# Rebalancing the mixing branch's k and q phases: qkv evacuation and bias moved to VectorE, gather matmuls split into four parts inside the q tile, stage orders changed

A Trainium2 kernel in raw Bass, reviewed for correctness before it was run.

## The reference

~~~python
import numpy as np
import jax
import jax.numpy as jnp
def _softmax(x, axis=-1):
    return jax.nn.softmax(x, axis=axis)
def _gelu(x):
    return jax.nn.gelu(x, approximate=True)
def _silu(x):
    return jax.nn.silu(x)
def _sigmoid(x):
    return jax.nn.sigmoid(x)
def _layernorm(x, axis=-1, eps=1e-05):
    m = jnp.mean(x, axis=axis, keepdims=True)
    v = jnp.var(x, axis=axis, keepdims=True)
    return (x - m) / jnp.sqrt(v + eps)
def _scatter_add(tgt, idx, src, axis=0):
    return tgt.at[idx].add(src)
def _segment_sum(src, seg, n):
    return jax.ops.segment_sum(src, seg, n)
kernel_name = 'mk_gps_d1_gnn_r32_99d6c5'
def setup_inputs(seed: int=0):
    np.random.seed(seed)
    _w = jnp.asarray
    def _rec_inputs():
        import jax
        import jax.numpy as jnp
        _gk = jax.random.key(seed)
        x = -0.0003713 + 1 * jax.random.normal(jax.random.fold_in(_gk, 1), (3125, 256), jnp.float32)
        _s = jax.random.randint(jax.random.fold_in(_gk, 2), (25000,), 0, 3125, jnp.int32)
        _d = jax.random.randint(jax.random.fold_in(_gk, 3), (25000,), 0, 3125, jnp.int32)
        _loop = jnp.arange(3125, dtype=jnp.int32)
        src = jnp.concatenate([_s, _d, _loop])
        dst = jnp.concatenate([_d, _s, _loop])
        _o = jnp.argsort(dst, stable=True)
        src = src[_o]
        dst = dst[_o]
        return (x, src, dst)
    x, src, dst = _rec_inputs()
    def _L0_gnn_setup():
        import jax, jax.numpy as jnp
        import numpy as np
        N = 50000
        E = 25000
        IN_C = 256
        HEADS = 8
        OUT_C = 32
        key = jax.random.key(seed)
        k1, k2, k3, k4, k5 = jax.random.split(key, 5)
        x = jax.random.normal(k1, (N, IN_C), dtype=jnp.float32)
        edge_index = jax.random.randint(k2, (2, E), 0, N, dtype=jnp.int64)
        lim_W = float(np.sqrt(6.0 / (IN_C + HEADS * OUT_C)))
        lim_a = float(np.sqrt(6.0 / (HEADS + OUT_C)))
        W = jax.random.uniform(k3, (IN_C, HEADS * OUT_C), minval=-lim_W, maxval=lim_W, dtype=jnp.float32)
        a_src = jax.random.uniform(k4, (HEADS, OUT_C), minval=-lim_a, maxval=lim_a, dtype=jnp.float32)
        a_dst = jax.random.uniform(k5, (HEADS, OUT_C), minval=-lim_a, maxval=lim_a, dtype=jnp.float32)
        return {'x': x, 'edge_index': edge_index, 'W': W, 'a_src': a_src, 'a_dst': a_dst}
    _L0_gnn_all = _L0_gnn_setup()
    _L0_gnn_in = {k: v for k, v in _L0_gnn_all.items() if k in ('W', 'a_src', 'a_dst')}
    del _L0_gnn_all
    def _L0_mix_setup():
        import jax, jax.numpy as jnp
        import numpy as np
        A, Bc, Cc = (0.5, 1.0, 1.0)
        H = 8
        EPS = 1e-12
        def _normalize(t):
            n = jnp.linalg.norm(t, axis=-1, keepdims=True)
            return t / jnp.maximum(n, EPS)
        key = jax.random.key(seed)
        ks = jax.random.split(key, 5)
        B, N, C = (8, 64, 256)
        D = C // H
        x = jax.random.normal(ks[0], (B, N, C), dtype=jnp.float32)
        Wqkv = jax.random.normal(ks[1], (3 * H * D, C), dtype=jnp.float32) * 0.02
        bqkv = jnp.zeros((3 * H * D,), dtype=jnp.float32)
        Wproj = jax.random.normal(ks[2], (C, H * D), dtype=jnp.float32) * 0.02
        bproj = jnp.zeros((C,), dtype=jnp.float32)
        temperature = jnp.ones((1, H, 1, 1), dtype=jnp.float32)
        return {'x': x, 'Wqkv': Wqkv, 'bqkv': bqkv, 'Wproj': Wproj, 'bproj': bproj, 'temperature': temperature}
    _L0_mix_all = _L0_mix_setup()
    _L0_mix_in = {k: v for k, v in _L0_mix_all.items() if k in ('Wqkv', 'bqkv', 'Wproj', 'bproj', 'temperature')}
    del _L0_mix_all
    def _L0_ffn_setup():
        import jax, jax.numpy as jnp
        import numpy as np
        C = 256
        HID = 1024
        E = 8
        TEMP = 1.0
        key = jax.random.key(seed)
        ks = jax.random.split(key, 7)
        x = jax.random.normal(ks[0], (8, 512, C), dtype=jnp.float32)
        W1 = jax.random.normal(ks[1], (C, HID), dtype=jnp.float32) * 0.02
        b1 = jnp.zeros((HID,), dtype=jnp.float32)
        Wg = jax.random.normal(ks[2], (HID, E), dtype=jnp.float32) * 0.02
        bg = jnp.zeros((E,), dtype=jnp.float32)
        Wd = jax.random.normal(ks[3], (E, HID, C), dtype=jnp.float32) * 0.02
        bd = jnp.zeros((E, C), dtype=jnp.float32)
        return {'x': x, 'W1': W1, 'b1': b1, 'Wg': Wg, 'bg': bg, 'Wd': Wd, 'bd': bd}
    _L0_ffn_all = _L0_ffn_setup()
    _L0_ffn_in = {k: v for k, v in _L0_ffn_all.items() if k in ('W1', 'b1', 'Wg', 'bg', 'Wd', 'bd')}
    del _L0_ffn_all
    return {'x': x, 'src': src, 'dst': dst, 'L0_gnn_W': _L0_gnn_in['W'], 'L0_gnn_a_src': _L0_gnn_in['a_src'], 'L0_gnn_a_dst': _L0_gnn_in['a_dst'], 'L0_mix_Wqkv': _L0_mix_in['Wqkv'], 'L0_mix_bqkv': _L0_mix_in['bqkv'], 'L0_mix_Wproj': _L0_mix_in['Wproj'], 'L0_mix_bproj': _L0_mix_in['bproj'], 'L0_mix_temperature': _L0_mix_in['temperature'], 'L0_ffn_W1': _L0_ffn_in['W1'], 'L0_ffn_b1': _L0_ffn_in['b1'], 'L0_ffn_Wg': _L0_ffn_in['Wg'], 'L0_ffn_bg': _L0_ffn_in['bg'], 'L0_ffn_Wd': _L0_ffn_in['Wd'], 'L0_ffn_bd': _L0_ffn_in['bd']}
def reference(x, src, dst, L0_gnn_W, L0_gnn_a_src, L0_gnn_a_dst, L0_mix_Wqkv, L0_mix_bqkv, L0_mix_Wproj, L0_mix_bproj, L0_mix_temperature, L0_ffn_W1, L0_ffn_b1, L0_ffn_Wg, L0_ffn_bg, L0_ffn_Wd, L0_ffn_bd):
    import jax
    import jax.numpy as jnp
    def _L0_gnn_ref(x, edge_index, W, a_src, a_dst):
        import jax, jax.numpy as jnp
        import numpy as np
        N = 50000
        E = 25000
        IN_C = 256
        HEADS = 8
        OUT_C = 32
        n = x.shape[0]
        H, D = a_src.shape
        x_proj = (x @ W).reshape(n, H, D)
        alpha_src = jnp.einsum('nhd,hd->nh', x_proj, a_src)
        alpha_dst = jnp.einsum('nhd,hd->nh', x_proj, a_dst)
        row, col = (edge_index[0], edge_index[1])
        e = alpha_src[row] + alpha_dst[col]
        m = jax.ops.segment_max(e, col, num_segments=n)
        m = jnp.where(jnp.isfinite(m), m, 0.0)
        e_exp = jnp.exp(e - m[col])
        s = jax.ops.segment_sum(e_exp, col, num_segments=n)
        att = e_exp / (s[col] + 1e-16)
        out = jax.ops.segment_sum(att[:, :, None] * x_proj[row], col, num_segments=n)
        return out.reshape(n, H * D)
    def _L0_mix_ref(x, Wqkv, bqkv, Wproj, bproj, temperature):
        import jax, jax.numpy as jnp
        import numpy as np
        A, Bc, Cc = (0.5, 1.0, 1.0)
        H = 8
        EPS = 1e-12
        def _normalize(t):
            n = jnp.linalg.norm(t, axis=-1, keepdims=True)
            return t / jnp.maximum(n, EPS)
        B, N, C = x.shape
        D = C // H
        scale = float(D) ** 0.25
        qkv = (x @ Wqkv.T + bqkv).reshape(B, N, 3, H, D)
        qkv = jnp.transpose(qkv, (2, 0, 3, 1, 4))
        q, k, v = (qkv[0], qkv[1], qkv[2])
        q = q * scale
        v1 = jnp.concatenate([jnp.ones((B, H, N, 1), dtype=v.dtype), v], axis=-1)
        qn = _normalize(q) * (scale * temperature)
        kn = _normalize(k) * scale
        vN = v1 / N
        kv_mod = jnp.einsum('bhni,bhnj,bhne->bhije', kn, kn, vN)
        kv = jnp.einsum('bhnd,bhne->bhde', kn, vN)
        vsum = jnp.sum(vN, axis=-2)[:, :, None, :]
        y = A * jnp.einsum('bhni,bhnj,bhije->bhne', qn, qn, kv_mod) + scale ** 2 * Bc * jnp.einsum('bhnd,bhde->bhne', qn, kv) + scale ** 4 * Cc * vsum
        y_norm, y = (y[..., :1], y[..., 1:])
        y = y / y_norm
        out = jnp.transpose(y, (0, 2, 1, 3)).reshape(B, N, H * D)
        return out @ Wproj.T + bproj
    def _L0_ffn_ref(x, W1, b1, Wg, bg, Wd, bd):
        import jax, jax.numpy as jnp
        import numpy as np
        C = 256
        HID = 1024
        E = 8
        TEMP = 1.0
        orig_shape = x.shape
        xf = x.reshape(-1, orig_shape[-1])
        H = jax.nn.gelu(xf @ W1 + b1, approximate=False)
        probs = jax.nn.softmax((H @ Wg + bg) / TEMP, axis=-1)
        assign = jnp.argmax(probs, axis=-1)
        out = jnp.zeros_like(xf)
        for e in range(Wd.shape[0]):
            y = H @ Wd[e] + bd[e]
            sel = (assign == e)[:, None]
            out = out + jnp.where(sel, probs[:, e:e + 1] * y, 0.0)
        return out.reshape(orig_shape)
    edge_index = jnp.stack([src, dst])
    xn = _layernorm(x, axis=-1)
    x = x + _L0_gnn_ref(xn, edge_index, L0_gnn_W, L0_gnn_a_src, L0_gnn_a_dst) + _L0_mix_ref(xn[None], L0_mix_Wqkv, L0_mix_bqkv, L0_mix_Wproj, L0_mix_bproj, L0_mix_temperature)[0]
    x = x + _L0_ffn_ref(_layernorm(x, axis=-1)[None], L0_ffn_W1, L0_ffn_b1, L0_ffn_Wg, L0_ffn_bg, L0_ffn_Wd, L0_ffn_bd)[0]
    return x
_drawn_inputs = setup_inputs
def setup_inputs(seed=0):
    import zlib
    import numpy as np
    out = dict(_drawn_inputs(seed))
    spreads = {'L0_mix_bqkv': (0.0, 0.297),
     'L0_mix_bproj': (0.0, 0.1),
     'L0_mix_temperature': (1.0, 0.6),
     'L0_ffn_b1': (0.0, 0.66),
     'L0_ffn_bg': (0.0, 0.408),
     'L0_ffn_bd': (0.0, 0.613)}
    factors = {'L0_gnn_a_dst': 8.0,
     'L0_mix_Wqkv': 8.0,
     'L0_ffn_W1': 2.911,
     'L0_ffn_Wg': 3.181,
     'L0_ffn_Wd': 3.53}
    for name, (base, spread) in spreads.items():
        noise = np.random.default_rng([zlib.crc32(name.encode()), seed]).standard_normal(out[name].shape)
        drawn = base * np.exp(spread * noise) if base else spread * noise
        out[name] = jnp.asarray(drawn.astype(out[name].dtype))
    for name, factor in factors.items():
        out[name] = (out[name] * factor).astype(out[name].dtype)
    return out
~~~

## The kernel before

This version passed the check below.

Parts that the change does not touch are left out, as marked.

~~~python
import concourse.bass as bass
from concourse import mybir
from contextlib import ExitStack
F32, BF16, I32 = mybir.dt.float32, mybir.dt.bfloat16, mybir.dt.int32
ALU, ACT, AX = mybir.AluOpType, mybir.ActivationFunctionType, mybir.AxisListType
ds = bass.ds
N, C, H, D = 3125, 256, 8, 32
P, T = 125, 25
E = 2 * 25000 + N
EP = 128
ET = -(-E // EP)
SLOTS = 8
SETS = ET // SLOTS
WIN = 80
BETWEEN = range(T, SETS - T)
XW = C + H
ROW = 3 * XW
NACC = N + EP
HID, NE = 1024, 8
ST = (N + NE * 127) // 128
HROW = HID + C
NOBODY = 4096
FD = 17
KW = FD * D
KROW = KW + D + 2
LN_EPS = 1e-5
SCALE = float(D) ** 0.25
PRE = 8
# ... lines 29 to 35 left out
def build(nc, x, src, dst, dst0, W, a_src, WqkvT, bqkv, WprojT, bproj, temp, W1, b1, Wg, bg, Wd, bd, out,
          table, hidden):
    with ExitStack() as ctx:
        def sb(name, shape, dt=F32):
            return ctx.enter_context(nc.sbuf_tensor(name, shape, dt))
        def bank(name):
            return ctx.enter_context(nc.psum_tensor(name, [128, 512], F32))
        def region(*alternatives):
            found, most = [], 0
            for tensors in alternatives:
                with ExitStack() as st:
                    size = 0
                    for name, shape, dt in tensors:
                        found.append(st.enter_context(nc.sbuf_tensor(name, shape, dt)))
# ... lines 50 to 56 left out
        def over(a, parts, off, dims):
            return bass.AP(a.tensor, a.offset + off, [[a.ap[0][0], parts], *dims])
        def at(a, t, lo=0, hi=None):
            hi = a.shape[-1] if hi is None else hi
            return a[:, ds(t, 1), lo:hi].rearrange("p o c -> p (o c)")
# ... lines 62 to 157 left out
        F = [F0h, F1]
        kkx = [kkx0, kkx1]
        hsb = [hs0, hs1, hs2, hs3]
        B = [bank(f"bank{i}") for i in range(8)]
# ... lines 162 to 165 left out
        def sem(name):
            names.append(name)
            return ctx.enter_context(nc.semaphore(name))
# ... lines 169 to 209 left out
        def skewed(e, front, back):
# ... lines 211 to 216 left out
            back(T - 1, 0, T // 2)
        def pipeline(e, count, unroll, *bodies):
            lead = max(l for _, l in bodies)
            def step(n, j, i):
# ... lines 221 to 232 left out
            for n in range(rounds * unroll, count):
                edge(n)
        def beside_q(body):
            first = SETS - T
            def shifted(t, b, i):
# ... lines 238 to 245 left out
        def _(sp):
# ... lines 247 to 257 left out
            sp.dma_start(base_row[:, :], row_bc(dst0, ET, 1)).then_inc(e_in, 16)
            sp.dma_start(WqkvT_sb[:, :, :], WqkvT.rearrange("(k p) n -> p k n", p=128)).then_inc(c_in, 16)
            sp.dma_start(WprojT_sb[:, :, :], WprojT.rearrange("(k p) n -> p k n", p=128)).then_inc(c_in, 16)
            sp.dma_start(bqkv_bc[:, :], row_bc(bqkv, 3 * C, P)).then_inc(c_in, 16)
            sp.dma_start(bproj_bc[:, :], row_bc(bproj, C, P)).then_inc(c_in, 16)
            sp.dma_start(temp_bc[:, :], row_bc(temp, H, P)).then_inc(c_in, 16)
# ... lines 264 to 268 left out
            sp.wait_ge(xb_out, 80)
            sp.wait_ge(k_acc.sem, k_acc.done(T - 1))
            for c in range(5):
                sp.dma_start(mixo[:, 5 * c:5 * c + 5, :],
                             hidden[5 * c * P:5 * (c + 1) * P, HID:HROW].rearrange("(t p) c -> p t c", p=P)).then_inc(xb_in, 16)
            sp.wait_ge(k_mm.sem, k_mm.done(T - 1))
            sp.wait_ge(consts, 1)
            sp.dma_start(Wg_sb[:, :, 0:NE], Wg.rearrange("(k p) e -> p k e", p=128)).then_inc(late_in, 16)
# ... lines 277 to 300 left out
        def _(pool):
# ... lines 302 to 349 left out
            def gather(u, b, i):
                pool.wait_ge(g_mm.sem, g_mm.ago(u, 2))
                gate()
                pool.tensor_copy(iidx[:, b, :], src_sb[:, ds(u * SLOTS, SLOTS)]).then_inc(g_idx.sem, 1)
                pool.wait_ge(g_idx.sem, g_idx.done(u))
                gate()
                for j in range(SLOTS):
                    pool.indirect_dma_start(out=rows[:, b, j, :], out_offset=None, in_=table,
                                            in_offset=bass.IndirectOffsetOnAxis(ap=iidx[:, b, j:j + 1], axis=0)
                                            ).then_inc(rows_in[b], 16)
            pipeline(pool, SETS, 2, (gather, 0))
            def regather(u, b, i):
                pool.wait_ge(r_mm.sem, u * SLOTS + (r_mm.pre - SLOTS))
                gate()
                pool.tensor_copy(iidx[:, b, :], src_sb[:, ds(u * SLOTS, SLOTS)]).then_inc(r_idx.sem, 1)
                pool.wait_ge(r_idx.sem, r_idx.done(u))
                gate()
# ... lines 367 to 371 left out
            with if_spread(pool):
                pool.wait_ge(g_mm.sem, g_mm.done(SETS - 1))
                pipeline(pool, SETS, 2, (regather, 0))
            pool.wait_ge(d_hout.sem, d_hout.done(T - 1))
            pool.wait_ge(x1_out, 16 * T)
            pool.wait_ge(routed, 1)
            def fetch(s, b, i):
# ... lines 379 to 384 left out
                pool.indirect_dma_start(out=hsb[b % 4][:, :], out_offset=None, in_=hidden,
                                        in_offset=bass.IndirectOffsetOnAxis(ap=ix[:, b:b + 1], axis=0),
                                        bounds_check=N - 1, oob_is_err=False).then_inc(hs_in[b % 4], 16)
            def put(s, b, i):
                pool.wait_ge(e_o.sem, e_o.done(s))
                gate()
                pool.indirect_dma_start(out=out, out_offset=bass.IndirectOffsetOnAxis(ap=ix[:, b:b + 1], axis=0),
                                        in_=so[:, b % 2, :], in_offset=None, bounds_check=N - 1,
                                        oob_is_err=False).then_inc(out_done[b % 4], 16)
            pipeline(pool, ST, 8, (fetch, 3), (put, 0))
        @block.scalar
        def _(act):
# ... lines 397 to 400 left out
            def keep(t, b, i):
                act.wait_ge(a_tr.sem, a_tr.done(t))
                act.wait_ge(a_mm.sem, a_mm.ago(t, 2))
                act.wait_ge(a_xnT.sem, a_xnT.ago(t, 2))
                act.activation(xs[:, b, :, :], over(B[2 + b][:, :], 128, 0, [[P, 2], [1, P]]), ACT.Copy).then_inc(a_xs.sem, 1)
            def raw(t, b, i):
                act.wait_ge(a_mm.sem, a_mm.done(t))
                gate()
                act.activation(at(raw_all, t), B[4 + b][0:P, 0:XW], ACT.Copy).then_inc(a_raw.sem, 1)
            skewed(act, keep, raw)
            act.wait_ge(big_v, 4)
            act.activation(raw_all[:, :, C:XW], raw_all[:, :, C:XW], ACT.Exp).then_inc(big_s, 1)
            def part_hi(t, b, i):
                act.wait_ge(a_y.sem, a_y.done(t))
                gate()
                act.activation(at(tb_all, t, 0, C), yw[:, b, :], ACT.Copy).then_inc(a_hi.sem, 1)
            def part_mid(t, b, i):
                act.wait_ge(a_r1.sem, a_r1.done(t))
                gate()
                act.activation(at(tb_all, t, C, 2 * C), y1[:, b, :], ACT.Copy).then_inc(a_mid.sem, 1)
            pipeline(act, T, 4, (part_hi, 1), (part_mid, 0))
            def k_stage(t, b, i):
                act.wait_ge(k_mm.sem, k_mm.ago(t, 2))
                gate()
                act.activation(kxs[:, b, :, :], xnT_all[:, :, ds(t * P, P)], ACT.Copy).then_inc(k_xs.sem, 1)
            def k_evac(t, b, i):
                act.wait_ge(k_mm.sem, k_mm.done(t))
                act.wait_ge(k_ss.sem, k_ss.ago(t, 1))
                act.activation(sq[:, :], B[2][0:P, :], ACT.Square).then_inc(k_sq.sem, 1)
                act.wait_ge(k_acc.sem, k_acc.ago(t, 2))
                act.activation(qkv[:, b, 0:512], B[2][0:P, :], ACT.Copy)
                act.activation(qkv[:, b, 512:768], B[3][0:P, 0:C], ACT.Copy).then_inc(k_qkv.sem, 1)
            def k_norm(t, b, i):
                act.wait_ge(k_mx.sem, k_mx.done(t))
                act.wait_ge(k_rc.sem, k_rc.ago(t, 1))
                act.activation(nrm[:, :], ss2[:, :], ACT.Sqrt).then_inc(k_nrm.sem, 1)
            def k_keep(t, b, i):
                act.wait_ge(k_kn.sem, k_kn.done(t))
                act.wait_ge(k_acc.sem, k_acc.ago(t, 2))
                act.activation(kkx[b][:, :, KW:KW + D], kd[:, :, 0:D], ACT.Copy)
                act.activation(over(kc[:, b, :], P, 0, [[D, H], [1, D]]), kd[:, :, 0:D], ACT.Copy).then_inc(k_kc.sem, 1)
            def k_onehot(u, b, i):
                act.wait_ge(g_mm.sem, g_mm.ago(u, 2))
                act.wait_ge(g_oh.sem, g_oh.ago(u, 1))
                gate()
                act.activation(doff[:, :], dloc_set[:, ds(u * SLOTS, SLOTS)], ACT.Copy).then_inc(g_do.sem, 1)
                act.wait_ge(g_do.sem, g_do.done(u))
                for j in range(SLOTS):
                    ins = act.activation(onehot[:, b, j, 0:WIN], iota_bf[:, 0:WIN], ACT.Abs, bias=doff[:, j:j + 1], scale=-1.0)
                ins.then_inc(g_dist.sem, 1)
                act.wait_ge(g_dist.sem, g_dist.done(u))
                act.activation(onehot[:, b, :, 0:WIN], onehot[:, b, :, 0:WIN], ACT.Relu, bias=1.0, scale=-1.0).then_inc(g_oh.sem, 1)
            act.wait_ge(big_v, 2)
            act.wait_ge(consts, 1)
            act.wait_ge(a_lo.sem, a_lo.done(T - 1))
            act.wait_ge(xb_out, 80)
            act.wait_ge(a_xnT.sem, a_xnT.done(T - 1))
            def clear_sums(t, b, i):
                if isinstance(t, int) and t == 0:
                    act.wait_ge(tab_out, 16 * T)
                    act.activation(wsum[:, :], over(iota_bf[:, :], 128, 0, [[0, NACC]]), ACT.Copy, scale=0.0).then_inc(acc_clear, 1)
            pipeline(act, T, 2, (k_norm, 1), (clear_sums, 1), (k_keep, 1), (k_onehot, 2), (k_evac, 2), (k_stage, 3))
            act.wait_ge(big_v, 7)
            def q_copy(t, b, i):
                act.wait_ge(q_t.sem, q_t.ago(t, 1))
                act.wait_ge(q_qq.sem, q_qq.ago(t * 2, 1))
                gate()
                act.activation(qd[:, :, 0:D], over(at(q_all, t), P, 0, [[D, H], [1, D]]), ACT.Copy)
                act.activation(qd[:, :, D:48], over(at(q_all, t), P, 0, [[D, H], [1, 16]]), ACT.Copy)
                act.activation(qs[:, :], at(q_all, t), ACT.Copy).then_inc(q_qd.sem, 1)
            def q_turned(t, b, i):
                act.wait_ge(q_t.sem, q_t.done(t))
                act.wait_ge(q_p.sem, q_p.ago(t * 2, 3))
                act.wait_ge(q_tq.sem, q_tq.ago(t, 2))
                act.activation(qT[:, b, :, :], over(B[7][:, :], 128, 0, [[P, 2], [1, P]]), ACT.Copy).then_inc(q_qT.sem, 1)
                act.activation(F0[:, b, :, :], over(B[7][:, :], 128, 0, [[P, 2], [1, P]]), ACT.Square).then_inc(q_f0.sem, 1)
            def q_pairs(h):
                def evacuate(t, b, i):
                    act.wait_ge(q_s.sem, q_s.done(t * 8 + h))
                    act.wait_ge(q_p.sem, q_p.ago(t * 2 + h // 4, 2))
                    act.activation(F[h // 4][:, h % 4, :, :], over(B[2 + h % 2][:, :], 128, 0, [[P, 4], [1, P]]),
                                   ACT.Copy).then_inc(q_f.sem, 1)
                return evacuate
            pipeline(act, T, 2, (q_turned, 1), (q_pairs(0), 1), (q_pairs(1), 1), (q_copy, 2),
                     *[(q_pairs(h), 1) for h in range(2, H)])
            act.wait_ge(g_final, 1)
            act.wait_ge(q_mo.sem, q_mo.done(T - 1))
            def c_stage(t, b, i):
                act.wait_ge(c_mm.sem, c_mm.ago(t, 2))
                gate()
                act.activation(c_w[:, b, :], wsum[:, ds(t * P, P)], ACT.Copy)
                act.activation(c_acc[:, b, :, :], acc[:, :, ds(t * P, P)], ACT.Copy).then_inc(c_in1.sem, 1)
            pipeline(act, T, 2, (c_stage, 0))
            act.wait_ge(stats_v, 2)
            act.activation(rstd[:, :], var[:, :], ACT.Sqrt).then_inc(stats_s, 1)
            def d_keep(t, b, i):
                act.wait_ge(d_tr.sem, d_tr.done(t))
                act.wait_ge(d_mm.sem, d_mm.ago(t * 2, 3))
                act.activation(dxs[:, b, :, :], over(B[2][:, :], 128, 0, [[P, 2], [1, P]]), ACT.Copy).then_inc(d_xs.sem, 1)
            def d_gelu(t, b, i):
                act.wait_ge(d_hout.sem, d_hout.ago(t, 2))
# ... lines 502 to 506 left out
            def d_evac(t, b, i):
                act.wait_ge(d_ht.sem, d_ht.done(t * 2 + 1))
                act.wait_ge(d_lm.sem, d_lm.ago(t, 1))
                act.activation(hT[:, 4:8, :], over(B[6][:, :], 128, 0, [[P, 4], [1, P]]), ACT.Copy).then_inc(d_e1.sem, 1)
            def d_partial(t, b, i):
                act.wait_ge(d_lm.sem, d_lm.done(t))
                act.wait_ge(d_ls.sem, d_ls.ago(t, 1))
                act.activation(gl[:, :], B[7][:, 0:P], ACT.Copy).then_inc(d_gl.sem, 1)
            pipeline(act, T, 2, (d_partial, 0), (d_keep, 4), (d_gelu, 3), (d_evac, 2))
            act.wait_ge(r_shifted, 1)
            act.activation(ex[:, :, :], r_a[:, :, :], ACT.Exp).then_inc(big_s, 1)
            def e_evac(s, b, i):
                act.wait_ge(e_tr.sem, e_tr.done(s * 2 + 1))
                act.wait_ge(e_mm.sem, e_mm.ago(s, 2))
                act.activation(hsT[:, b, 1, :], B[5 + 2 * b][:, :], ACT.Copy).then_inc(e_e1.sem, 1)
            pipeline(act, ST, 2, (e_evac, 0))
        @block.vector
        def _(dve):
# ... lines 525 to 587 left out
            def rest(t, b, i):
                dve.wait_ge(a_hi.sem, a_hi.done(t))
                dve.wait_ge(a_lo.sem, a_lo.ago(t, 4))
                dve.tensor_tensor(y1[:, b, :], yw[:, b, :], at(tb_all, t, 0, C), ALU.subtract).then_inc(a_r1.sem, 1)
            def low(t, b, i):
                dve.wait_ge(a_mid.sem, a_mid.done(t))
                dve.tensor_tensor(at(tb_all, t, 2 * C, 3 * C), y1[:, b, :], at(tb_all, t, C, 2 * C),
# ... lines 595 to 598 left out
            dve.tensor_reduce(gatesum[:, :], over(ident[:, :], 128, 0, [[1, NE], [32, 4]]), AX.X, ALU.add)
            def g_onehot(u, b, i):
                dve.wait_ge(g_mm.sem, g_mm.ago(u, 2))
                dve.tensor_tensor(onehot[:, b, :, 0:WIN], over(iota_bf[:, :], 128, 0, [[0, SLOTS], [1, WIN]]),
                                  over(dloc_set[:, ds(u * SLOTS, SLOTS)], 128, 0, [[1, SLOTS], [0, WIN]]),
                                  ALU.is_equal).then_inc(g_oh.sem, 1)
            def g_add(u, b, i):
                first = dve.value_load(base_row[0:1, ds(u * SLOTS, 1)], min_val=0, max_val=N - 1)
                dve.wait_ge(g_mm.sem, g_mm.done(u))
                dve.wait_ge(g_acc.sem, g_acc.ago(u, 1))
                dve.tensor_tensor(acc[:, :, ds(first, WIN)], acc[:, :, ds(first, WIN)],
                                  over(psG[b][:, :], 128, 0, [[EP, 2], [1, WIN]]), ALU.add)
                dve.tensor_tensor(wsum[:, ds(first, WIN)], wsum[:, ds(first, WIN)], psG[b][:, 2 * EP:2 * EP + WIN],
                                  ALU.add).then_inc(g_acc.sem, 1)
            dve.wait_ge(big_p, 2)
            dve.tensor_copy(span_i[:, :], span_all[:, :]).then_inc(big_v, 1)
            dve.wait_ge(c_in, 96)
            dve.wait_ge(xb_out, 80)
            link(dve.tensor_scalar(normfac[:, 0:H], temp_bc[:, :], SCALE, None, ALU.mult))
            link(dve.memset(normfac[:, H:], SCALE))
            dve.wait_ge(a_lo.sem, a_lo.done(T - 1))
            for b in range(2):
                link(dve.memset(kkx[b][:, :, KW + D:KROW], 1.0))
            dve.sem_inc(big_v, 1)
            def clear_sums(t, b, i):
                if isinstance(t, int) and t == 0:
                    dve.wait_ge(tab_out, 16 * T)
                    dve.memset(acc[:, :, :], 0.0).then_inc(acc_clear, 1)
                    dve.wait_ge(acc_clear, 2)
            def k_sums(t, b, i):
                dve.wait_ge(k_sq.sem, k_sq.done(t))
                dve.wait_ge(k_mx.sem, k_mx.ago(t, 1))
                dve.tensor_reduce(ss[:, :], sq[:, :].rearrange("p (a d) -> p a d", d=D), AX.X, ALU.add).then_inc(k_ss.sem, 1)
                dve.wait_ge(k_ss.sem, k_ss.done(t))
                dve.wait_ge(k_nrm.sem, k_nrm.ago(t, 1))
                dve.tensor_tensor(ss2[:, :], ss[:, :], normeps[:, :], ALU.max).then_inc(k_mx.sem, 1)
            def k_features(t, b, i):
                dve.wait_ge(k_nrm.sem, k_nrm.done(t))
                dve.reciprocal(rcp[:, :], nrm[:, :]).then_inc(k_rc.sem, 1)
                dve.wait_ge(k_rc.sem, k_rc.done(t))
                dve.tensor_tensor(rn[:, :], rcp[:, :], normfac[:, :], ALU.mult).then_inc(k_rn.sem, 1)
                dve.wait_ge(k_rn.sem, k_rn.done(t))
                dve.wait_ge(k_qkv.sem, k_qkv.done(t))
                dve.wait_ge(k_kkv.sem, k_kkv.ago(t, 1))
                dve.wait_ge(k_kc.sem, k_kc.ago(t, 1))
                k_rnb = over(rn[:, :], P, H, [[1, H], [0, D]])
                dve.tensor_tensor(kd[:, :, 0:D], over(qkv[:, b, :], P, C, [[D, H], [1, D]]), k_rnb, ALU.mult)
                dve.tensor_tensor(kd[:, :, D:48], over(qkv[:, b, :], P, C, [[D, H], [1, 16]]),
                                  over(rn[:, :], P, H, [[1, H], [0, 16]]), ALU.mult)
                dve.tensor_tensor(over(at(q_all, t), P, 0, [[D, H], [1, D]]),
                                  over(qkv[:, b, :], P, 0, [[D, H], [1, D]]), over(rn[:, :], P, 0, [[1, H], [0, D]]),
                                  ALU.mult).then_inc(k_kn.sem, 1)
                dve.wait_ge(k_kn.sem, k_kn.done(t))
                dve.wait_ge(k_acc.sem, k_acc.ago(t, 2))
                dve.tensor_tensor(over(kkx[b][:, :, :], P, 0, [[KROW, H], [D, FD], [1, D]]),
                                  over(kd[:, :, :], P, 0, [[48, H], [0, FD], [1, D]]),
                                  over(kd[:, :, :], P, 0, [[48, H], [1, FD], [1, D]]), ALU.mult).then_inc(k_kkv.sem, 1)
            pipeline(dve, T, 2, (g_add, 0), (k_sums, 1), (k_features, 1), (clear_sums, 1))
            dve.wait_ge(k_kc.sem, k_kc.done(T - 1))
            for u in BETWEEN:
                g_onehot(u, u % 2, u // 2)
            for g in range(2):
                dve.wait_ge(k_acc.sem, k_acc.done(T - 1))
                accA, accC = B[4 + g], B[6]
                for dd, nd, f in ((0, 1, 0.5 / N), (1, 15, 1.0 / N), (16, 1, 0.5 / N)):
                    srcA = over(accA[:, :], 128, dd * D, [[D, nd], [1, D]]) if dd < 16 else over(accC[:, :], 128, 66 * g, [[D, 1], [1, D]])
                    ins = dve.tensor_scalar(KV[:, g, dd:dd + nd, :], srcA, f, None, ALU.mult)
                ins.then_inc(kx_ready, 1)
                dve.tensor_scalar(KL[:, g, 0, :], accC[:, 66 * g + D:66 * g + 2 * D], SCALE ** 2 / N, None, ALU.mult)
                dve.tensor_scalar(vsum[:, g:g + 1], accC[:, 66 * g + 2 * D:66 * g + 2 * D + 1], SCALE ** 4 / N, None, ALU.mult)
# ... lines 669 to 679 left out
            dve.sem_inc(big_v, 1)
            def q_weigh(t, b, i):
                dve.wait_ge(q_T.sem, q_T.done(t))
                dve.wait_ge(q_nr.sem, q_nr.ago(t, 1))
# ... lines 684 to 686 left out
                ins.then_inc(q_tq.sem, 1)
            def q_features(hf):
                def multiply(t, b, i):
                    dve.wait_ge(q_qd.sem, q_qd.done(t))
# ... lines 691 to 694 left out
                return multiply
            def q_divide(t, b, i):
                dve.wait_ge(q_nr.sem, q_nr.done(t))
                dve.wait_ge(q_rn.sem, q_rn.ago(t, 1))
# ... lines 699 to 704 left out
                dve.wait_ge(q_p.sem, q_p.done(t * 2 + 1))
                dve.wait_ge(q_pm.sem, q_pm.ago(t, 1))
                for g in range(2):
                    ins = dve.scalar_tensor_tensor(yT[:, g, :], psN[b][:, g * P:(g + 1) * P], vsum[:, g:g + 1],
                                                   rnn[:, g, :], ALU.add, ALU.mult)
                ins.then_inc(q_yev.sem, 1)
            def q_residual(t, b, i):
                dve.wait_ge(q_pm.sem, q_pm.done(t))
                dve.tensor_tensor(at(mixo, t), B[7][0:P, 0:C], at(mixo, t), ALU.add).then_inc(q_mo.sem, 1)
            for u in BETWEEN:
                g_add(u, u % 2, u // 2)
            dve.wait_ge(xb_in, 80)
            pipeline(dve, T, 2, (q_weigh, 1), (beside_q(g_onehot), 1), (q_features(0), 2), (q_divide, 1), (q_residual, 0),
                     (q_features(1), 2), (beside_q(g_add), 0))
            def redo_onehot(m, j, i):
                dve.wait_ge(r_mm.sem, r_mm.ago(m, 4))
                dve.tensor_scalar(onehot[:, 0, j, :], iota_bf[:, :], dloc_tile[:, ds(m, 1)], None, ALU.is_equal).then_inc(r_oh.sem, 1)
            def redo_add(m, j, i):
                first = dve.value_load(base_row[0:1, ds(m, 1)], min_val=0, max_val=N - 1)
                dve.wait_ge(r_mm.sem, r_mm.done(m))
                dve.wait_ge(r_acc.sem, r_acc.ago(m, 1))
                dve.tensor_tensor(acc[:, :, ds(first, EP)], acc[:, :, ds(first, EP)],
                                  over(psG[j % 2][:, :], 128, 0, [[EP, 2], [1, EP]]), ALU.add)
                dve.tensor_tensor(wsum[0:32, ds(first, EP)], wsum[0:32, ds(first, EP)], psG[j % 2][0:32, 2 * EP:3 * EP],
                                  ALU.add).then_inc(r_acc.sem, 1)
            dve.wait_ge(g_acc.sem, g_acc.done(SETS - 1))
            with if_spread(dve):
                dve.memset(acc[:, :, :], 0.0)
                dve.memset(wsum[:, :], 0.0).then_inc(big_v, 1)
                dve.wait_ge(big_v, 8)
                pipeline(dve, ET, 4, (redo_onehot, 2), (redo_add, 0))
                dve.wait_ge(r_acc.sem, r_acc.done(ET - 1))
            dve.sem_inc(g_final, 1)
# ... lines 738 to 831 left out
            def e_out(s, b, i):
# ... lines 833 to 838 left out
                dve.scalar_tensor_tensor(so[:, b % 2, :], t1[:, :], order_p[:, ds(s, 1)], hsb[b][:, HID:HROW],
                                         ALU.mult, ALU.add).then_inc(e_o.sem, 1)
            pipeline(dve, ST, 4, (e_evac, 1), (e_out, 0))
        @block.tensor
        def _(pe):
# ... lines 844 to 846 left out
                pe.wait_ge(a_xn.sem, a_xn.done(t))
                pe.wait_ge(a_xs.sem, a_xs.ago(t, 2))
                for k in range(2):
                    ins = pe.transpose(B[2 + b][:, k * P:(k + 1) * P], xn[:, b, 128 * k:128 * k + 128], ident[0:P, 0:P])
                ins.then_inc(a_tr.sem, 1)
            def a_back(t, b, i):
                pe.wait_ge(a_xs.sem, a_xs.done(t))
                pe.wait_ge(a_raw.sem, a_raw.ago(t, 2))
                for k in range(2):
                    ins = pe.matmul(B[4 + b][0:P, 0:XW], xs[:, b, k, :], W_sb[:, k, :], start=(k == 0), stop=(k == 1))
                ins.then_inc(a_mm.sem, 1)
            skewed(pe, a_front, a_back)
            def g_set(u, b, i):
                pe.wait_ge(rows_in[b], i * (16 * SLOTS) + 16 * SLOTS)
                pe.wait_ge(g_oh.sem, g_oh.done(u))
                pe.wait_ge(g_acc.sem, g_acc.ago(u, 2))
                for c in range(2):
                    for j in range(SLOTS):
                        for part in range(3):
                            pe.matmul(psG[b][:, EP * c:EP * c + WIN], rows[:, b, j, part * C + 128 * c:part * C + 128 * c + 128],
                                      onehot[:, b, j, 0:WIN], start=(j == 0 and part == 0), stop=(j == SLOTS - 1 and part == 2))
                for j in range(SLOTS):
                    q = j % 4
                    ins = pe.matmul(psG[b][32 * q:32 * q + 32, 2 * EP:2 * EP + WIN], rows[:, b, j, 3 * C - 8:ROW],
                                    onehot[:, b, j, 0:WIN], start=(j < 4), stop=(j >= 4), skip_group_check=True)
                ins.then_inc(g_mm.sem, 1)
            pe.wait_ge(consts, 1)
            pe.wait_ge(a_raw.sem, a_raw.done(T - 1))
            for bnk in (4, 5, 6):
                pe.matmul(B[bnk][:, :], Mdiag[:, 0, :], over(Mdiag[:, :, :], 128, 0, [[0, 4], [1, 128]]), start=True, stop=True)
            pe.wait_ge(c_in, 96)
            pe.wait_ge(big_v, 6)
            def k_front(t, b, i):
                pe.wait_ge(k_xs.sem, k_xs.done(t))
                pe.wait_ge(k_qkv.sem, k_qkv.ago(t, 1))
                for lo, hi, bank in ((0, 512, B[2]), (512, 768, B[3])):
                    for k in range(2):
                        pe.matmul(bank[0:P, 0:hi - lo], kxs[:, b, k, :], WqkvT_sb[:, k, lo:hi], start=(k == 0), stop=False)
                    ins = pe.matmul(bank[0:P, 0:hi - lo], rones[0:1, :], bqkv_bc[0:1, lo:hi], start=False, stop=True)
                ins.then_inc(k_mm.sem, 1)
            def k_back(t, b, i):
                v = qkv[:, b, 2 * C:3 * C]
                pe.wait_ge(k_kkv.sem, k_kkv.done(t))
                pe.wait_ge(k_kc.sem, k_kc.done(t))
                for g in range(2):
                    for hq in range(4):
                        h = 4 * g + hq
                        pe.matmul(B[4 + g][D * hq:D * hq + D, :], v[:, D * h:D * h + D], kkx[b][:, h, 0:512],
                                  start=False, stop=False, skip_group_check=True)
                for g in range(2):
                    for hq in range(4):
                        h = 4 * g + hq
                        pe.matmul(B[6][D * hq:D * hq + D, 66 * g:66 * g + 65], v[:, D * h:D * h + D],
                                  kkx[b][:, h, 512:577], start=False, stop=False, skip_group_check=True)
                for g in range(2):
                    kn = kc[:, b, 128 * g:128 * g + 128]
                    pe.matmul(B[6][:, 132 + 129 * g:132 + 129 * g + 128], kn, kn, start=False, stop=False, skip_group_check=True)
                    ins = pe.matmul(B[6][:, 132 + 129 * g + 128:132 + 129 * g + 129], kn, kkx[b][:, 0, 576:577],
                                    start=False, stop=False, skip_group_check=True)
                ins.then_inc(k_acc.sem, 1)
            pipeline(pe, T, 2, (k_back, 0), (k_front, 2), (g_set, 1))
            for g in range(2):
                pe.wait_ge(kx_ready, 1 + g)
# ... lines 910 to 913 left out
                u = BETWEEN[g]
                g_set(u, u % 2, u // 2)
            pe.wait_ge(big_v, 7)
            def q_turn(t, b, i):
                pe.wait_ge(q_qd.sem, q_qd.done(t))
                pe.wait_ge(q_mo.sem, q_mo.ago(t, 2))
                pe.wait_ge(q_f0.sem, q_f0.ago(t, 1))
                for g in range(2):
                    ins = pe.transpose(B[7][:, g * P:(g + 1) * P], qs[:, 128 * g:128 * g + 128], ident[0:P, 0:P])
                ins.then_inc(q_t.sem, 1)
            def q_products(t, b, g):
                pe.wait_ge(q_f.sem, q_f.done(t * 8 + 4 * g + 3))
                for G in range(4):
                    for hq in range(4):
                        ins = pe.matmul(psN[b][D * hq:D * hq + D, g * P:(g + 1) * P], Mpair[:, g, G, D * hq:D * hq + D],
                                        F[g][:, hq, G, :], start=False, stop=(G == 3), skip_group_check=True)
                ins.then_inc(q_p.sem, 1)
            def q_tile(t, b, i):
                ps = psN[b]
                def linear():
                    pe.wait_ge(q_f0.sem, q_f0.done(t))
                    pe.wait_ge(q_yev.sem, q_yev.ago(t, 2))
                    pe.wait_ge(q_nn.sem, q_nn.ago(t, 1))
                    for g in range(2):
                        ins = pe.matmul(B[4][:, g * P:(g + 1) * P], Mgram[:, g, :], qT[:, b, g, :], start=True, stop=True)
                    ins.then_inc(q_T.sem, 1)
                    for g in range(2):
                        pe.matmul(ps[:, g * P:(g + 1) * P], Mdiag[:, g, :], F0[:, b, g, :], start=(g == 0), stop=False, skip_group_check=True)
                    for g in range(2):
                        pe.matmul(ps[:, g * P:(g + 1) * P], Mlin[:, g, :], qT[:, b, g, :], start=False, stop=False, skip_group_check=True)
                for h in range(H):
                    if h % 4 == 0:
                        pe.wait_ge(q_qq.sem, q_qq.done(t * 2 + h // 4))
                    pe.wait_ge(q_f.sem, q_f.ago(t * 8 + h, 2))
                    for G in range(4):
                        ins = pe.transpose(B[2 + h % 2][:, G * P:(G + 1) * P], qq[:, h, 128 * G:128 * G + 128], ident[0:P, 0:P])
                    ins.then_inc(q_s.sem, 1)
                    if h == 2:
                        linear()
                    if h == 5:
                        pe.wait_ge(q_tq.sem, q_tq.done(t))
                        pe.matmul(over(B[4][:, :], 128, 2 * P, [[1, 2 * P]]), blockones[:, :], over(TQ[:, :, :], 128, 0, [[1, 2 * P]]),
                                  start=True, stop=True).then_inc(q_nr.sem, 1)
                    if h == 5:
                        q_products(t, b, 0)
            def q_last_products(t, b, i):
                q_products(t, b, 1)
            def q_project(t, b, i):
                pe.wait_ge(q_yev.sem, q_yev.done(t))
                pe.wait_ge(q_mo.sem, q_mo.ago(t, 1))
                for g in range(2):
                    ins = pe.matmul(B[7][0:P, 0:C], yT[:, g, :], WprojT_sb[:, g, :], start=(g == 0), stop=(g == 1))
                ins.then_inc(q_pm.sem, 1)
            pipeline(pe, T, 2, (q_tile, 1), (q_project, 0), (q_last_products, 1), (beside_q(g_set), 0), (q_turn, 2))
            def redo_tile(m, j, i):
                if j % SLOTS == 0:
                    pe.wait_ge(redo_in[j // SLOTS], i * (16 * SLOTS) + 16 * SLOTS)
                pe.wait_ge(r_oh.sem, r_oh.done(m))
                pe.wait_ge(r_acc.sem, r_acc.ago(m, 2))
                for c in range(2):
                    for part in range(3):
                        pe.matmul(psG[j % 2][:, EP * c:EP * c + EP],
                                  rows[:, j // SLOTS, j % SLOTS, part * C + 128 * c:part * C + 128 * c + 128],
                                  onehot[:, 0, j % 4, :], start=(part == 0), stop=(part == 2))
                pe.matmul(psG[j % 2][0:32, 2 * EP:3 * EP], rows[:, j // SLOTS, j % SLOTS, 3 * C - 8:ROW],
                          onehot[:, 0, j % 4, :], start=True, stop=True).then_inc(r_mm.sem, 1)
            with if_spread(pe):
                pipeline(pe, ET, 2 * SLOTS, (redo_tile, 0))
            pe.wait_ge(g_final, 1)
            def c_turn(t, b, i):
                pe.wait_ge(c_in1.sem, c_in1.done(t))
                pe.wait_ge(c_q.sem, c_q.ago(t, 4))
                for g in range(2):
                    pe.transpose(B[2 + b][0:P, 128 * g:128 * g + 128], c_acc[:, b % 2, g, :], ident[:, :])
                pe.matmul(B[2 + b][0:P, C:C + H], c_w[:, b % 2, :], partsum[:, :], start=True, stop=True).then_inc(c_mm.sem, 1)
            pipeline(pe, T, 4, (c_turn, 0))
            pe.wait_ge(late_in, 64)
            pe.wait_ge(c_in, 96)
# ... lines 992 to 1022 left out
            def d_gate_sum(t, b, i):
                pe.wait_ge(d_gl.sem, d_gl.done(t))
                pe.matmul(B[7][0:P, P:P + NE], gl[:, :], gatesum[:, :], start=True, stop=True).then_inc(d_ls.sem, 1)
            pipeline(pe, T, 2, (d_turn, 4), (d_hidden(0), 3), (d_gate_sum, 0), (d_hidden(1), 3), (d_gate, 1), (d_turn_hidden, 2))
            pe.wait_ge(r_chosen, 1)
            pe.matmul(B[2][0:P, 0:T * NE], rtri[:, :], r_a[:, :, :].rearrange("p t e -> p (t e)"), start=True, stop=True)
            pe.matmul(B[3][0:P, 0:T * NE], rones[:, :], r_a[:, :, :].rearrange("p t e -> p (t e)"), start=True, stop=True).then_inc(r_counts, 1)
            pe.wait_ge(r_spread, 1)
            for t in range(T):
# ... lines 1032 to 1053 left out
def kernel(**inputs):
# ... lines 1055 to 1071 left out
    for name, a in laid_out.items():
        a = _np.ascontiguousarray(a)
        arrays[f"in_{name}"] = a
        args.append(nc.dram_tensor(f"in_{name}", a.shape, _mybir.dt.from_np(a.dtype), kind="ExternalInput").ap())
    args.append(nc.dram_tensor("out_0", (N, C), _mybir.dt.float32, kind="ExternalOutput").ap())
    args.append(nc.dram_tensor("table", (N, ROW), _mybir.dt.bfloat16, kind="Internal").ap())
    args.append(nc.dram_tensor("hidden", (N, HROW), _mybir.dt.float32, kind="Internal").ap())
# ... lines 1079 to 1082 left out
~~~

## The change

The change shifts work between engines in the two loops that overlap the mixing branch with the edge gather. In the k phase, VectorE now evacuates the qkv projection and adds the bias from the broadcast `bqkv_bc`, which removes the rank-one bias matmuls. ScalarE squares the finished `qkv` instead of reading PSUM. In the q phase each edge set's matmuls are cut into four parts and placed between the transposes of `q_tile`, with the one-hot built one step earlier and the add moved forward, so that TensorE fills the time it would spend waiting for evacuations.

~~~diff
--- before.py
+++ after.py
@@ -422,16 +422,12 @@
             def k_stage(t, b, i):
                 act.wait_ge(k_mm.sem, k_mm.ago(t, 2))
                 gate()
                 act.activation(kxs[:, b, :, :], xnT_all[:, :, ds(t * P, P)], ACT.Copy).then_inc(k_xs.sem, 1)
-            def k_evac(t, b, i):
-                act.wait_ge(k_mm.sem, k_mm.done(t))
+            def k_norm(t, b, i):
+                act.wait_ge(k_qkv.sem, k_qkv.done(t))
                 act.wait_ge(k_ss.sem, k_ss.ago(t, 1))
-                act.activation(sq[:, :], B[2][0:P, :], ACT.Square).then_inc(k_sq.sem, 1)
-                act.wait_ge(k_acc.sem, k_acc.ago(t, 2))
-                act.activation(qkv[:, b, 0:512], B[2][0:P, :], ACT.Copy)
-                act.activation(qkv[:, b, 512:768], B[3][0:P, 0:C], ACT.Copy).then_inc(k_qkv.sem, 1)
-            def k_norm(t, b, i):
+                act.activation(sq[:, :], qkv[:, b, 0:2 * C], ACT.Square).then_inc(k_sq.sem, 1)
                 act.wait_ge(k_mx.sem, k_mx.done(t))
                 act.wait_ge(k_rc.sem, k_rc.ago(t, 1))
                 act.activation(nrm[:, :], ss2[:, :], ACT.Sqrt).then_inc(k_nrm.sem, 1)
             def k_keep(t, b, i):
@@ -458,9 +454,9 @@
             def clear_sums(t, b, i):
                 if isinstance(t, int) and t == 0:
                     act.wait_ge(tab_out, 16 * T)
                     act.activation(wsum[:, :], over(iota_bf[:, :], 128, 0, [[0, NACC]]), ACT.Copy, scale=0.0).then_inc(acc_clear, 1)
-            pipeline(act, T, 2, (k_norm, 1), (clear_sums, 1), (k_keep, 1), (k_onehot, 2), (k_evac, 2), (k_stage, 3))
+            pipeline(act, T, 2, (k_stage, 3), (k_norm, 1), (clear_sums, 1), (k_keep, 1), (k_onehot, 2))
             act.wait_ge(big_v, 7)
             def q_copy(t, b, i):
                 act.wait_ge(q_t.sem, q_t.ago(t, 1))
                 act.wait_ge(q_qq.sem, q_qq.ago(t * 2, 1))
@@ -624,8 +620,13 @@
                 if isinstance(t, int) and t == 0:
                     dve.wait_ge(tab_out, 16 * T)
                     dve.memset(acc[:, :, :], 0.0).then_inc(acc_clear, 1)
                     dve.wait_ge(acc_clear, 2)
+            def k_bias(t, b, i):
+                dve.wait_ge(k_mm.sem, k_mm.done(t))
+                dve.wait_ge(k_acc.sem, k_acc.ago(t, 2))
+                dve.tensor_tensor(qkv[:, b, 0:512], B[2][0:P, :], bqkv_bc[:, 0:512], ALU.add)
+                dve.tensor_tensor(qkv[:, b, 512:768], B[3][0:P, 0:C], bqkv_bc[:, 512:768], ALU.add).then_inc(k_qkv.sem, 1)
             def k_sums(t, b, i):
                 dve.wait_ge(k_sq.sem, k_sq.done(t))
                 dve.wait_ge(k_mx.sem, k_mx.ago(t, 1))
                 dve.tensor_reduce(ss[:, :], sq[:, :].rearrange("p (a d) -> p a d", d=D), AX.X, ALU.add).then_inc(k_ss.sem, 1)
@@ -637,9 +638,8 @@
                 dve.reciprocal(rcp[:, :], nrm[:, :]).then_inc(k_rc.sem, 1)
                 dve.wait_ge(k_rc.sem, k_rc.done(t))
                 dve.tensor_tensor(rn[:, :], rcp[:, :], normfac[:, :], ALU.mult).then_inc(k_rn.sem, 1)
                 dve.wait_ge(k_rn.sem, k_rn.done(t))
-                dve.wait_ge(k_qkv.sem, k_qkv.done(t))
                 dve.wait_ge(k_kkv.sem, k_kkv.ago(t, 1))
                 dve.wait_ge(k_kc.sem, k_kc.ago(t, 1))
                 k_rnb = over(rn[:, :], P, H, [[1, H], [0, D]])
                 dve.tensor_tensor(kd[:, :, 0:D], over(qkv[:, b, :], P, C, [[D, H], [1, D]]), k_rnb, ALU.mult)
@@ -652,9 +652,9 @@
                 dve.wait_ge(k_acc.sem, k_acc.ago(t, 2))
                 dve.tensor_tensor(over(kkx[b][:, :, :], P, 0, [[KROW, H], [D, FD], [1, D]]),
                                   over(kd[:, :, :], P, 0, [[48, H], [0, FD], [1, D]]),
                                   over(kd[:, :, :], P, 0, [[48, H], [1, FD], [1, D]]), ALU.mult).then_inc(k_kkv.sem, 1)
-            pipeline(dve, T, 2, (g_add, 0), (k_sums, 1), (k_features, 1), (clear_sums, 1))
+            pipeline(dve, T, 2, (k_bias, 1), (g_add, 0), (k_sums, 1), (k_features, 1), (clear_sums, 1))
             dve.wait_ge(k_kc.sem, k_kc.done(T - 1))
             for u in BETWEEN:
                 g_onehot(u, u % 2, u // 2)
             for g in range(2):
@@ -713,10 +713,10 @@
                 dve.tensor_tensor(at(mixo, t), B[7][0:P, 0:C], at(mixo, t), ALU.add).then_inc(q_mo.sem, 1)
             for u in BETWEEN:
                 g_add(u, u % 2, u // 2)
             dve.wait_ge(xb_in, 80)
-            pipeline(dve, T, 2, (q_weigh, 1), (beside_q(g_onehot), 1), (q_features(0), 2), (q_divide, 1), (q_residual, 0),
-                     (q_features(1), 2), (beside_q(g_add), 0))
+            pipeline(dve, T, 2, (q_weigh, 1), (beside_q(g_add), 0), (q_features(0), 2), (q_divide, 1), (q_residual, 0),
+                     (q_features(1), 2), (beside_q(g_onehot), 2))
             def redo_onehot(m, j, i):
                 dve.wait_ge(r_mm.sem, r_mm.ago(m, 4))
                 dve.tensor_scalar(onehot[:, 0, j, :], iota_bf[:, :], dloc_tile[:, ds(m, 1)], None, ALU.is_equal).then_inc(r_oh.sem, 1)
             def redo_add(m, j, i):
@@ -855,22 +855,28 @@
                 for k in range(2):
                     ins = pe.matmul(B[4 + b][0:P, 0:XW], xs[:, b, k, :], W_sb[:, k, :], start=(k == 0), stop=(k == 1))
                 ins.then_inc(a_mm.sem, 1)
             skewed(pe, a_front, a_back)
-            def g_set(u, b, i):
-                pe.wait_ge(rows_in[b], i * (16 * SLOTS) + 16 * SLOTS)
-                pe.wait_ge(g_oh.sem, g_oh.done(u))
-                pe.wait_ge(g_acc.sem, g_acc.ago(u, 2))
-                for c in range(2):
-                    for j in range(SLOTS):
-                        for part in range(3):
-                            pe.matmul(psG[b][:, EP * c:EP * c + WIN], rows[:, b, j, part * C + 128 * c:part * C + 128 * c + 128],
-                                      onehot[:, b, j, 0:WIN], start=(j == 0 and part == 0), stop=(j == SLOTS - 1 and part == 2))
-                for j in range(SLOTS):
+            def g_part(u, b, i, part):
+                if part == 0:
+                    pe.wait_ge(rows_in[b], i * (16 * SLOTS) + 16 * SLOTS)
+                    pe.wait_ge(g_oh.sem, g_oh.done(u))
+                    pe.wait_ge(g_acc.sem, g_acc.ago(u, 2))
+                for j in range(2 * part, 2 * part + 2):
+                    for c in range(2):
+                        for low in range(3):
+                            pe.matmul(psG[b][:, EP * c:EP * c + WIN], rows[:, b, j, low * C + 128 * c:low * C + 128 * c + 128],
+                                      onehot[:, b, j, 0:WIN], start=(j == 0 and c == 0 and low == 0),
+                                      stop=(j == SLOTS - 1 and low == 2), skip_group_check=True)
+                for j in range(2 * part, 2 * part + 2):
                     q = j % 4
                     ins = pe.matmul(psG[b][32 * q:32 * q + 32, 2 * EP:2 * EP + WIN], rows[:, b, j, 3 * C - 8:ROW],
-                                    onehot[:, b, j, 0:WIN], start=(j < 4), stop=(j >= 4), skip_group_check=True)
-                ins.then_inc(g_mm.sem, 1)
+                                    onehot[:, b, j, 0:WIN], start=False, stop=(j >= 4), skip_group_check=True)
+                if part == 3:
+                    ins.then_inc(g_mm.sem, 1)
+            def g_set(u, b, i):
+                for part in range(4):
+                    g_part(u, b, i, part)
             pe.wait_ge(consts, 1)
             pe.wait_ge(a_raw.sem, a_raw.done(T - 1))
             for bnk in (4, 5, 6):
                 pe.matmul(B[bnk][:, :], Mdiag[:, 0, :], over(Mdiag[:, :, :], 128, 0, [[0, 4], [1, 128]]), start=True, stop=True)
@@ -878,12 +884,12 @@
             pe.wait_ge(big_v, 6)
             def k_front(t, b, i):
                 pe.wait_ge(k_xs.sem, k_xs.done(t))
                 pe.wait_ge(k_qkv.sem, k_qkv.ago(t, 1))
-                for lo, hi, bank in ((0, 512, B[2]), (512, 768, B[3])):
-                    for k in range(2):
-                        pe.matmul(bank[0:P, 0:hi - lo], kxs[:, b, k, :], WqkvT_sb[:, k, lo:hi], start=(k == 0), stop=False)
-                    ins = pe.matmul(bank[0:P, 0:hi - lo], rones[0:1, :], bqkv_bc[0:1, lo:hi], start=False, stop=True)
+                for k in range(2):
+                    pe.matmul(B[2][0:P, :], kxs[:, b, k, :], WqkvT_sb[:, k, 0:512], start=(k == 0), stop=(k == 1))
+                for k in range(2):
+                    ins = pe.matmul(B[3][0:P, 0:C], kxs[:, b, k, :], WqkvT_sb[:, k, 512:768], start=(k == 0), stop=(k == 1))
                 ins.then_inc(k_mm.sem, 1)
             def k_back(t, b, i):
                 v = qkv[:, b, 2 * C:3 * C]
                 pe.wait_ge(k_kkv.sem, k_kkv.done(t))
@@ -927,8 +933,9 @@
                     for hq in range(4):
                         ins = pe.matmul(psN[b][D * hq:D * hq + D, g * P:(g + 1) * P], Mpair[:, g, G, D * hq:D * hq + D],
                                         F[g][:, hq, G, :], start=False, stop=(G == 3), skip_group_check=True)
                 ins.then_inc(q_p.sem, 1)
+            BESIDE = (1, 3, 4, 6)
             def q_tile(t, b, i):
                 ps = psN[b]
                 def linear():
                     pe.wait_ge(q_f0.sem, q_f0.done(t))
@@ -947,8 +954,10 @@
                     pe.wait_ge(q_f.sem, q_f.ago(t * 8 + h, 2))
                     for G in range(4):
                         ins = pe.transpose(B[2 + h % 2][:, G * P:(G + 1) * P], qq[:, h, 128 * G:128 * G + 128], ident[0:P, 0:P])
                     ins.then_inc(q_s.sem, 1)
+                    if h in BESIDE:
+                        beside_q(lambda u, p, k: g_part(u, p, k, BESIDE.index(h)))(t, b, i)
                     if h == 2:
                         linear()
                     if h == 5:
                         pe.wait_ge(q_tq.sem, q_tq.done(t))
@@ -963,9 +972,9 @@
                 pe.wait_ge(q_mo.sem, q_mo.ago(t, 1))
                 for g in range(2):
                     ins = pe.matmul(B[7][0:P, 0:C], yT[:, g, :], WprojT_sb[:, g, :], start=(g == 0), stop=(g == 1))
                 ins.then_inc(q_pm.sem, 1)
-            pipeline(pe, T, 2, (q_tile, 1), (q_project, 0), (q_last_products, 1), (beside_q(g_set), 0), (q_turn, 2))
+            pipeline(pe, T, 2, (q_tile, 1), (q_project, 0), (q_last_products, 1), (q_turn, 2))
             def redo_tile(m, j, i):
                 if j % SLOTS == 0:
                     pe.wait_ge(redo_in[j // SLOTS], i * (16 * SLOTS) + 16 * SLOTS)
                 pe.wait_ge(r_oh.sem, r_oh.done(m))
~~~

## The check

The check is the build for the chip, then a run in the instruction-level simulator with its race detector on. The run must end, and the outputs must be finite and agree with the reference within bounds. The ways it can end:

A. it passes
B. a data race: two accesses to the same memory (SBUF, PSUM or DRAM) that nothing orders, a PSUM bank conflict among them
C. a semaphore race: a wait that different increments can meet, or an increment or clear that is not ordered with a wait and can change what the wait sees
D. deadlock or hang: instructions wait on each other for ever, whether the build finds the cycle, the simulator stops, or the run times out
E. NaN or inf turns up in an output or on the way
F. wrong values: finite, but they differ from the reference by more than the check allows
G. a read of memory that was never written or still holds another tile's data, or an access out of bounds
H. the build refuses the kernel: no space, an operand or instruction that the hardware rules do not allow, or a check of the builder such as low-precision accumulation
I. the chip stops the program with an error

## The review, before the run

**psG accumulation (most changed).** The three low parts, two column halves and the weight columns now interleave in one bank. Only `j == 0 and c == 0 and low == 0` carries `start`. That matmul has 128 output partitions, so it covers all four quadrants. By the Trainium skill's PSUM page it clears the written-bits of the whole bank there. The first `c == 1` matmul and the four weight quadrants then find clear bits and overwrite. A second `start` would have wiped open sums, and none remains. `linear()` already relies on the same rule with `start=(g == 0)`. Per column the order is still j, then low part, so the sums are unchanged.

**q phase, deadlock.** For PE step n:
- `q_tile(n+1)` reaches part 0 after h=1 and needs `g_oh` of n+1, the last act of DVE step n-1. It also needs `g_acc` of n-1, from that same step.
- DVE step n-1 needs `q_p`, `q_pm`, `q_nr` and `q_s` from PE step n-1, and nothing from PE step n.
- `q_weigh(n+1)` needs `q_T`, which follows part 0. Part 0 does not need `g_add(n)`.
- `g_add(n)` needs `g_mm(n)`, raised at h=6 of PE step n-1.
- `g_onehot(n+2)` needs `g_mm(n)`, raised at the same place.

In the prologue, u=27 is built at DVE step -2 and needs `g_mm(25)` from BETWEEN (25, 26). Part 0 of u=27 needs `g_acc(25)`, and DVE does that add before the pipeline. The last set is 27+24=51=SETS-1. `g_mm` still rises once per set, at part 3. BESIDE has four entries, so parts 0 to 3 each run once.

**Reuse of onehot, rows, psG.** `g_mm.ago(u, 2)` guards onehot and rows, and `g_acc.ago(u, 2)` in part 0 guards psG. DVE reads psG of n while PE writes the other bank.

**k phase, deadlock.** For DVE step n:
- `k_bias(n+1)` needs `k_mm(n+1)` and `k_acc(n-1)`, both from PE step n-1.
- `k_front(n+2)` at PE step n needs `k_qkv(n+1)`, the first act of DVE step n.
- `k_stage(n+3)`, now first on ACT, needs `k_mm(n+1)`, also from PE step n-1.
- `k_norm(n+1)` and `k_sums(n+1)` exchange `k_sq`, `k_mx` and `k_nrm` without a cycle.

The maximum leads stay at 3, 1 and 2.

**qkv.** The writer is now DVE. The removed `k_qkv` wait in `k_features` is the suspicious line, because the VectorE page says back-to-back instructions do not make a read-after-write safe. The order survives: `k_bias` raises `k_qkv`, ACT's Square waits for it and raises `k_sq`, and `k_sums` waits for `k_sq` before `k_features` runs. For overwriting slot b, `k_acc.ago(t, 2)` covers PE's v read. The earlier `k_sq` wait covers ACT's read.

**B[2], B[3].** `k_mm` orders PE's write before the DVE read. `k_qkv.ago(t, 1)` orders that read before the next write. ACT no longer touches these banks in this phase.

**bqkv_bc.** It is loaded with P rows by `row_bc(bqkv, 3 * C, P)`, and DVE waits `c_in` 96. Its last reader now runs after `k_mm(T-1)`, while SP loads late weights behind `k_mm.done(T - 1)`. If they share space, that wait alone would be too weak. SP has already waited `k_acc.done(T - 1)`, which follows `k_kkv(T-1)` and so every `k_bias`.

**First write of qkv over older tenants.** `k_bias(0)` follows `k_mm(0)`, hence `k_xs(0)`, hence all of ACT's waits ahead of its k pipeline.

**g_oh with two producers.** `k_onehot(24)` still precedes `k_keep(24)` on ACT, and DVE waits `k_kc.done(T - 1)` before its own increments.

**Operands and numerics.** Each bias add has one PSUM and one SBUF input, both at partition 0 and 512 or 256 wide. Square covers the same 512 q and k columns, bias included.

**Least trusted.** The hidden body of `beside_q` is now called four times per tile with lead 1. The parity and trip number it derives feed `rows_in[b]`. It served leads 0 and 1 before, and u, b and i come from the same step arguments.

A 87, B 4, C 1, D 3, E 1, F 2, G 1, H 1, I 0.
Forecast: A.

## The result

The version passed the check.

## Which parts matter

Each of these was run through the same check:

- the change without its part at lines 426 to 433 (from `def k_evac(t, b, i):`) of the kernel before: deadlocked ("DeadlockException: Deadlock detected! / simulate(): machine quiescent with 5 timeline(s) still parked — deadlock: /   core 0 I-1132: parked on SemWait { wait: SyncWait { sync_type: semaphore, id: 171, ant_name: Some("k_mx"), wait_mode: sem_ge_imm, wait_value: Some(9), wait_reg: None }, receive_overhead_ns: 4 }")

## Why

**The Square and its handshake.** This is the one place a run decides. The change drops `k_evac` from ACT's pipeline and moves the Square into the new `k_norm`, which raises `k_sq` and then waits on `k_mx`.

In the run without lines 426 to 433, the old `k_norm` stands, and its first instruction is `act.wait_ge(k_mx.sem, k_mx.done(t))`. `k_evac` is still defined above it, but the new `pipeline(act, ...)` line no longer schedules it. On DVE, `k_sums` begins with `dve.wait_ge(k_sq.sem, k_sq.done(t))`, and its later `ALU.max` raises `k_mx`. So ACT waits for DVE, and DVE waits for a `k_sq` increment that no scheduled instruction gives. The root is a missing producer, not a cycle among live stages.

The printed wait is on `k_mx` at 9. That matches `PRE = 8` plus one, the first trip, though the definition of `done` is left out. In the full change the Square precedes the `k_mx` wait, so the exchange runs `k_qkv`, `k_sq`, `k_mx`, `k_nrm`.

**qkv without its wait.** `k_features` loses its `k_qkv` wait although DVE now writes `qkv`. ACT's `act.wait_ge(k_qkv.sem, k_qkv.done(t))` stands before the Square, and `k_sums` waits for that Square's `k_sq` before `k_features` runs. The order therefore goes through ACT. Had Square kept reading `B[2][0:P, :]` behind `k_mm` alone, that chain would be gone and the bias missing from the norms (not run).

Slot reuse is closed by `k_acc.ago(t, 2)` for PE's read of v, and by DVE's earlier `k_sq` wait for ACT's read.

**B[2] and B[3].** `k_mm` orders PE's write before `k_bias`. `pe.wait_ge(k_qkv.sem, k_qkv.ago(t, 1))` orders that read before the next write.

**One `start` per psG set.** The old loop finished column half `c = 0` for all j before `c = 1` started, so a second `start` did no harm. The new loop alternates the halves for each j. If `start` had stayed per half, the one at `j = 0, c = 1` would clear the bits of half 0, and `j = 1` would overwrite the first slot's sum there. If the weight matmuls had kept `start=(j < 4)`, part 0 would wipe quadrants 0 and 1 in the same way. Both would give finite wrong values (not run). The new code starts only at `j == 0 and c == 0 and low == 0`, on 128 output partitions, and sets `start=False` for the weights.

**The one-hot's lead.** At PE step n, `q_tile(n+1)` runs part 0 after h = 1, and `linear()` at h = 2 raises `q_T(n+1)`. On DVE, `q_weigh(n+1)` leads step n and waits for that `q_T`. With the old lead of 1, the one-hot of the same tile would stand behind `q_weigh(n+1)`, while part 0, ahead of `linear()`, waited for it: a deadlock (not run). Lead 2 places the one-hot at the end of DVE step n-1. Its own wait, `g_mm.ago(u, 2)`, asks for the set of tile n-1 and is met by part 3 of PE step n-2.

**Counts.** `SETS` is 52 and `T` is 25, so the q loop covers sets 27 to 51. Each set raises `g_mm` once, at `part == 3`.

**Not settled.** The bodies of `pipeline` and `beside_q`, the definition of `psG` and the sharing of SBUF regions are left out. That they fit rests on the pass alone. No run isolates the `start` flags, the leads or the removed `k_qkv` wait.

## On a chip

The pass leaves open real timing and the effect of a PSUM overlap that the simulator might not model: the Trainium skill's PSUM page says two engines on one bank and quadrant raise an error without stalling. The code guards B[2], B[3] and psG with semaphores, each raised by the last engine instruction of its stage, but no chip run is shown, nor any measure of the speed the change is after.

## The review in hindsight

The forecast was right. The k phase rested on tracing the order of `qkv` through a third party: "ACT's Square waits for it and raises `k_sq`, and `k_sums` waits for `k_sq` before `k_features` runs". The run with a part left out confirms that this Square must be scheduled: without it the `k_sq`, `k_mx` exchange never starts. The psG paragraph also found the fact that matters, that no second `start` remains in the bank.

One step was loose. On `beside_q` the review wrote "It served leads 0 and 1 before", which points at the four calls inside `q_tile` at lead 1. The new lead in the diff is `(beside_q(g_onehot), 2)`, and the note does not name it, although the q paragraph had used that lead correctly. The review also did not say why the old lead, behind `q_weigh`, would no longer do. The wait of `q_weigh` on `q_T`, set beside part 0 ahead of `linear()`, shows it on the page.

## What to carry to other kernels

When work moves from one engine's stage to another's, list every semaphore the old stage raised and find the scheduled instruction that raises it now; a stage that is defined but not in the pipeline raises nothing, and a wait that it alone could meet parks for ever. When a wait is removed, look for another chain that still carries the order, even through a different engine. When accumulation groups in one PSUM bank go from sequential to interleaved, recheck each `start`, because it clears the written-bits of the whole bank in the quadrants it writes.
